# Respread of the attention-input layer norm inside the first FFN: later statistics and scaling, and transposes moved to the next chunk's start in the D1/D2 banks

A Trainium2 kernel in raw Bass, reviewed for correctness before it was run.

## The reference

~~~python
import numpy as np
import jax
import jax.numpy as jnp
def _softmax(x, axis=-1):
    return jax.nn.softmax(x, axis=axis)
def _gelu(x):
    return jax.nn.gelu(x, approximate=True)
def _silu(x):
    return jax.nn.silu(x)
def _sigmoid(x):
    return jax.nn.sigmoid(x)
def _layernorm(x, axis=-1, eps=1e-05):
    m = jnp.mean(x, axis=axis, keepdims=True)
    v = jnp.var(x, axis=axis, keepdims=True)
    return (x - m) / jnp.sqrt(v + eps)
def _scatter_add(tgt, idx, src, axis=0):
    return tgt.at[idx].add(src)
def _segment_sum(src, seg, n):
    return jax.ops.segment_sum(src, seg, n)
kernel_name = 'mk_macaron_d1_jaxref_r8_b83ca2'
def setup_inputs(seed: int=0):
    np.random.seed(seed)
    _w = jnp.asarray
    def _L0_attn_setup():
        import jax, jax.numpy as jnp
        import numpy as np
        MIN_TIMESCALE = 1.0
        MAX_TIMESCALE = 10000.0
        def llama_rope(x):
            B, S, N, H = x.shape
            half = H // 2
            fraction = 2.0 * jnp.arange(0, half, dtype=jnp.float32) / H
            timescale = MIN_TIMESCALE * (MAX_TIMESCALE / MIN_TIMESCALE) ** fraction
            position = jnp.arange(S, dtype=jnp.float32)[None, :, None, None]
            sinusoid = position / timescale[None, None, None, :]
            sin, cos = (jnp.sin(sinusoid), jnp.cos(sinusoid))
            xr = x.astype(jnp.float32).reshape(B, S, N, half, 2)
            x1, x2 = (xr[..., 0], xr[..., 1])
            r1 = x1 * cos - x2 * sin
            r2 = x2 * cos + x1 * sin
            out = jnp.stack((r1, r2), axis=-1).reshape(B, S, N, H)
            return out.astype(x.dtype)
        key = jax.random.key(seed)
        kx, kq, kk, kv, ko = jax.random.split(key, 5)
        B, S, D, N, H = (4, 256, 256, 16, 128)
        x = jax.random.normal(kx, (B, S, D), dtype=jnp.float32)
        wq = jax.random.normal(kq, (D, N, H), dtype=jnp.float32) / np.sqrt(D)
        wk = jax.random.normal(kk, (D, N, H), dtype=jnp.float32) / np.sqrt(D)
        wv = jax.random.normal(kv, (D, N, H), dtype=jnp.float32) / np.sqrt(D)
        wo = jax.random.normal(ko, (N, H, D), dtype=jnp.float32) / np.sqrt(N * H)
        return {'x': x, 'wq': wq, 'wk': wk, 'wv': wv, 'wo': wo}
    _L0_attn_in = _L0_attn_setup()
    def _L0_ffn_setup():
        import jax, jax.numpy as jnp
        import numpy as np
        NUM_EXPERTS = 8
        TOP_K = 2
        LORA_ALPHA = 2.0
        LORA_RANK = 16
        D_MODEL = 256
        D_HIDDEN = 704
        key = jax.random.key(seed)
        ks = jax.random.split(key, 11)
        B, S, D, H, E, R = (2, 128, D_MODEL, D_HIDDEN, NUM_EXPERTS, LORA_RANK)
        sd = 1.0 / np.sqrt(D)
        sh = 1.0 / np.sqrt(H)
        x = jax.random.normal(ks[0], (B, S, D), jnp.float32)
        gate_w = jax.random.normal(ks[1], (E, D), jnp.float32) * sd
        w_up = jax.random.normal(ks[2], (H, D), jnp.float32) * sd
        w_gate = jax.random.normal(ks[3], (H, D), jnp.float32) * sd
        w_down = jax.random.normal(ks[4], (D, H), jnp.float32) * sh
        up_A = jax.random.normal(ks[5], (E, R, D), jnp.float32) * sd
        up_B = jax.random.normal(ks[6], (E, H, R), jnp.float32) * 0.02
        gate_A = jax.random.normal(ks[7], (E, R, D), jnp.float32) * sd
        gate_B = jax.random.normal(ks[8], (E, H, R), jnp.float32) * 0.02
        down_A = jax.random.normal(ks[9], (E, R, H), jnp.float32) * sh
        down_B = jax.random.normal(ks[10], (E, D, R), jnp.float32) * 0.02
        return {'x': x, 'gate_w': gate_w, 'w_up': w_up, 'w_gate': w_gate, 'w_down': w_down, 'up_A': up_A, 'up_B': up_B, 'gate_A': gate_A, 'gate_B': gate_B, 'down_A': down_A, 'down_B': down_B}
    _L0_ffn_in = _L0_ffn_setup()
    _d = {'L0_attn_x': _L0_attn_in['x'], 'L0_attn_wq': _L0_attn_in['wq'], 'L0_attn_wk': _L0_attn_in['wk'], 'L0_attn_wv': _L0_attn_in['wv'], 'L0_attn_wo': _L0_attn_in['wo'], 'L0_ffn_gate_w': _L0_ffn_in['gate_w'], 'L0_ffn_w_up': _L0_ffn_in['w_up'], 'L0_ffn_w_gate': _L0_ffn_in['w_gate'], 'L0_ffn_w_down': _L0_ffn_in['w_down'], 'L0_ffn_up_A': _L0_ffn_in['up_A'], 'L0_ffn_up_B': _L0_ffn_in['up_B'], 'L0_ffn_gate_A': _L0_ffn_in['gate_A'], 'L0_ffn_gate_B': _L0_ffn_in['gate_B'], 'L0_ffn_down_A': _L0_ffn_in['down_A'], 'L0_ffn_down_B': _L0_ffn_in['down_B']}
    _x0 = _d['L0_attn_x']
    _d['L0_attn_x'] = jax.random.normal(jax.random.fold_in(jax.random.key(seed), 1), (2, 1024, 256), dtype=_x0.dtype)
    del _x0
    return _d
def reference(L0_attn_x, L0_attn_wq, L0_attn_wk, L0_attn_wv, L0_attn_wo, L0_ffn_gate_w, L0_ffn_w_up, L0_ffn_w_gate, L0_ffn_w_down, L0_ffn_up_A, L0_ffn_up_B, L0_ffn_gate_A, L0_ffn_gate_B, L0_ffn_down_A, L0_ffn_down_B):
    def _L0_attn_ref(x, wq, wk, wv, wo):
        import jax, jax.numpy as jnp
        import numpy as np
        MIN_TIMESCALE = 1.0
        MAX_TIMESCALE = 10000.0
        def llama_rope(x):
            B, S, N, H = x.shape
            half = H // 2
            fraction = 2.0 * jnp.arange(0, half, dtype=jnp.float32) / H
            timescale = MIN_TIMESCALE * (MAX_TIMESCALE / MIN_TIMESCALE) ** fraction
            position = jnp.arange(S, dtype=jnp.float32)[None, :, None, None]
            sinusoid = position / timescale[None, None, None, :]
            sin, cos = (jnp.sin(sinusoid), jnp.cos(sinusoid))
            xr = x.astype(jnp.float32).reshape(B, S, N, half, 2)
            x1, x2 = (xr[..., 0], xr[..., 1])
            r1 = x1 * cos - x2 * sin
            r2 = x2 * cos + x1 * sin
            out = jnp.stack((r1, r2), axis=-1).reshape(B, S, N, H)
            return out.astype(x.dtype)
        q = jnp.einsum('bsd,dnh->bsnh', x, wq)
        k = jnp.einsum('bsd,dnh->bsnh', x, wk)
        v = jnp.einsum('bsd,dnh->bsnh', x, wv)
        q = llama_rope(q)
        k = llama_rope(k)
        head_dim = q.shape[-1]
        q = q / jnp.sqrt(jnp.asarray(head_dim, q.dtype))
        S = q.shape[1]
        logits = jnp.einsum('bqnh,bknh->bnqk', q, k)
        causal = jnp.tril(jnp.ones((S, S), dtype=bool))
        logits = jnp.where(causal[None, None, :, :], logits, jnp.asarray(-1e+30, logits.dtype))
        probs = jax.nn.softmax(logits.astype(jnp.float32), axis=-1).astype(v.dtype)
        attn = jnp.einsum('bnqk,bknh->bqnh', probs, v)
        return jnp.einsum('bqnh,nhd->bqd', attn, wo)
    def _L0_ffn_ref(x, gate_w, w_up, w_gate, w_down, up_A, up_B, gate_A, gate_B, down_A, down_B):
        import jax, jax.numpy as jnp
        import numpy as np
        NUM_EXPERTS = 8
        TOP_K = 2
        LORA_ALPHA = 2.0
        LORA_RANK = 16
        D_MODEL = 256
        D_HIDDEN = 704
        B, S, D = x.shape
        H = w_up.shape[0]
        gate_logits = jnp.einsum('bsd,ed->bse', x, gate_w)
        topw, sel = jax.lax.top_k(gate_logits, TOP_K)
        topw = jax.nn.softmax(topw.astype(jnp.float32), axis=1).astype(x.dtype)
        xt = x.reshape(-1, D)
        wf = topw.reshape(-1, TOP_K)
        sf = sel.reshape(-1, TOP_K)
        base_up = xt @ w_up.T
        base_gate = xt @ w_gate.T
        mixed_h = jnp.zeros((xt.shape[0], H), x.dtype)
        lora_down = jnp.zeros_like(xt)
        for e in range(NUM_EXPERTS):
            c = jnp.sum(jnp.where(sf == e, wf, 0.0), axis=1)
            lo_up = LORA_ALPHA * (xt @ up_A[e].T @ up_B[e].T)
            lo_gate = LORA_ALPHA * (xt @ gate_A[e].T @ gate_B[e].T)
            h_e = jax.nn.silu(base_up + lo_up) * (base_gate + lo_gate)
            ch = c[:, None] * h_e
            mixed_h = mixed_h + ch
            lora_down = lora_down + LORA_ALPHA * (ch @ down_A[e].T @ down_B[e].T)
        out = mixed_h @ w_down.T + lora_down
        return out.reshape(B, S, D)
    x = L0_attn_x
    x = x + 0.5 * _L0_ffn_ref(_layernorm(x, axis=-1), L0_ffn_gate_w, L0_ffn_w_up, L0_ffn_w_gate, L0_ffn_w_down, L0_ffn_up_A, L0_ffn_up_B, L0_ffn_gate_A, L0_ffn_gate_B, L0_ffn_down_A, L0_ffn_down_B)
    x = x + _L0_attn_ref(_layernorm(x, axis=-1), L0_attn_wq, L0_attn_wk, L0_attn_wv, L0_attn_wo)
    x = x + 0.5 * _L0_ffn_ref(_layernorm(x, axis=-1), L0_ffn_gate_w, L0_ffn_w_up, L0_ffn_w_gate, L0_ffn_w_down, L0_ffn_up_A, L0_ffn_up_B, L0_ffn_gate_A, L0_ffn_gate_B, L0_ffn_down_A, L0_ffn_down_B)
    return x
_drawn_inputs = setup_inputs
def setup_inputs(seed=0):
    import zlib
    import numpy as np
    out = dict(_drawn_inputs(seed))
    spreads = {}
    factors = {'L0_ffn_gate_w': 8.0,
     'L0_ffn_w_up': 8.0,
     'L0_ffn_w_gate': 8.0,
     'L0_ffn_w_down': 7.872,
     'L0_ffn_up_A': 8.0,
     'L0_ffn_up_B': 8.0,
     'L0_ffn_gate_A': 8.0,
     'L0_ffn_gate_B': 8.0,
     'L0_ffn_down_A': 8.0,
     'L0_ffn_down_B': 8.0}
    for name, (base, spread) in spreads.items():
        noise = np.random.default_rng([zlib.crc32(name.encode()), seed]).standard_normal(out[name].shape)
        drawn = base * np.exp(spread * noise) if base else spread * noise
        out[name] = jnp.asarray(drawn.astype(out[name].dtype))
    for name, factor in factors.items():
        out[name] = (out[name] * factor).astype(out[name].dtype)
    return out
~~~

## The kernel before

This version passed the check below.

Parts that the change does not touch are left out, as marked.

~~~python
from contextlib import ExitStack
import numpy as np
import concourse.bass as bass
from concourse import mybir
ALU = mybir.AluOpType
ACT = mybir.ActivationFunctionType
AX = mybir.AxisListType
F32 = mybir.dt.float32
F32R = mybir.dt.float32r
BF16 = mybir.dt.bfloat16
U32 = mybir.dt.uint32
I32 = mybir.dt.int32
ds = bass.ds
P = 128
BATCH, SEQ, D = 2, 1024, 256
TOKENS = BATCH * SEQ
TILES = TOKENS // P
SEQ_TILES = SEQ // P
KT = D // P
CHUNK = 512
CHUNKS = TOKENS // CHUNK
CT = CHUNK // P
HEADS, HD = 16, 128
PAIRS = HEADS // 2
EXPERTS, RANK, HIDDEN = 8, 16, 704
ER = EXPERTS * RANK
FULL = HIDDEN // P
TAIL = HIDDEN - FULL * P
HT = FULL + 1
ALPHA = 2.0
EPS = 1e-5
SCALE = 1.0 / float(np.sqrt(np.float32(HD)))
MASKED = -1e30
HUGE = 3.0e38
BASE_TILES = 2 * FULL + 1
LORA_TILES = 2 * FULL + 2
OFF_A = 0
OFF_ROUTE = OFF_A + KT * 2 * ER
OFF_BASE = OFF_ROUTE + KT * EXPERTS
OFF_LORA = OFF_BASE + KT * BASE_TILES * P
OFF_DOWN_A = OFF_LORA + LORA_TILES * P
OFF_DOWN = OFF_DOWN_A + HT * ER
OFF_DOWN_B = OFF_DOWN + HT * D
FFN_COLS = OFF_DOWN_B + D
EARLY_SPLITS = 6
PIECES = 5
PIECE = FFN_COLS // PIECES
SPLITS = 2 * PIECES
SPLIT = FFN_COLS // SPLITS
assert SPLIT * SPLITS == FFN_COLS
MASK_ROWS = 4 * EXPERTS
ROUTE_CHAIN, ROUTE_MAX, ROUTE_SHIFTED, ROUTE_SUMMED = 12, 6, 7, 8
EX_M1, EX_CM1, EX_M2, EX_CM2, EX_C1, EX_C2 = range(6)
EX_COLS = 6 * P
BU, BG, L0, L1, D1, D2, OUT0, OUT1 = range(8)
SPREAD_BANKS = [BU, D1, D2, BU, D1, D2]
LN_BANKS = [(BU, BG), (L0, L1), (D1, D2), (OUT0, OUT1)]
LOGIT_BANKS = [BU, BG, D2, BU]
TURNED_BANKS = [D1, D1, D1, OUT0]
T_BANK, PV_BANK, MISC_BANK = 4, 6, 7
UNITS = 4
STEPS = UNITS * SEQ_TILES
T_LAG, PV_LAG, OUT_LAG = 2, 5, 8
ROPE_LAG = 2
DRAIN_STEPS = OUT_LAG + 1
EARLY_NORMS = 3
STATS_AT, STATS_STEP = [-11, -6, 6], [1, 1, 0]
NORM_AT, TURN_AT = [-1, 2, 7], [2, 3, 8]
SPLIT_AT, DRAIN_SPLITS = 3, 5
GROUPS_AT = [0, 1, 2, 3, 4, 6, 8, 10]
UNIT_GROUPS = 12
KINDS = ["v", "k", "q", "o"]
RAW_OF = {"k": 0, "q": 1, "v": 2, "o": 2}
# ... lines 74 to 81 left out
def build(nc, x_in, ffn_w, expand_w, attn_w, rope_w, out):
    with ExitStack() as ctx:
        def sem(name):
            return ctx.enter_context(nc.semaphore(name))
        def sbuf(stack, name, shape, dt=F32):
            return stack.enter_context(nc.sbuf_tensor(name, shape, dt))
# ... lines 88 to 98 left out
        ps = ctx.enter_context(nc.psum_tensor("ps", [P, 8, 512], F32))
# ... lines 100 to 240 left out
        stored = sem("stored")
        def need(eng, semaphore, count):
            if not isinstance(count, int) or count > 0:
                eng.wait_ge(semaphore, count)
        def low(eng, dst, src, high):
            return eng.tensor_tensor(dst, src, high.bitcast(F32), ALU.subtract)
        def logitsT(c):
# ... lines 248 to 334 left out
        def _(sp):
# ... lines 336 to 366 left out
            with sp.Fori(0, CHUNKS) as c:
                sp.wait_ge(x_updated, 2 * c + (2 * CHUNKS + 2))
                sp.dma_start(out_view[c], chunk_tiles(c)).then_inc(stored, 16)
            sp.wait_ge(stored, 16 * CHUNKS)
        @block.gpsimd
        def _(pool):
# ... lines 373 to 378 left out
            pool.affine_select(out=causal[:, SEQ - P:], in_=causal[:, SEQ - P:], compare_op=ALU.is_ge,
                               fill=MASKED, base=0, pattern=[[-1, P]], channel_multiplier=1)\
                .then_inc(consts_made, 1)
            def layer_norm(n, k=0):
                pool.wait_ge(ln_var, n + 1)
                pool.tensor_tensor(rstd[:, k], var_eps[:, k], minus_half[:], ALU.pow).then_inc(ln_rstd, 1)
            def split_ffn(f, n):
                pool.wait_ge(w_high, SPLITS * f + n + 1)
# ... lines 387 to 395 left out
            def ffn_chunk(g, c, f, first):
                for s in range(2):
                    pool.wait_ge(um_high, 4 * g + 3 + s)
                    if s == 0:
                        need(pool, lora_done, 22 * g)
                    low(pool, um_l[:, 2 + s], (up_act, hid)[s][:, 1], um_h[:, 2 + s])\
                        .then_inc(um_ready2, 1)
                for m in range(HT):
                    rows = P if m < FULL else TAIL
                    for j in range(2 if m < FULL else 1):
                        pool.wait_ge(hid_high, 12 * g + 2 * m + j + 1)
                        low(pool, hid_l[0:rows, m % 2, j], hid[0:rows, j], hid_h[0:rows, m % 2, j])\
                            .then_inc(hid_ready, 1)
                        if m == 0 and j == 0 and f == 0 and not first:
                            layer_norm(c + 3)
                    if m < FULL:
                        pool.wait_ge(mixed_high, 6 * g + m + 1)
                        low(pool, mixed_l[:, m % 2], mixed[:], mixed_h[:, m % 2]).then_inc(mixed_ready, 1)
            def ffn(f):
                if f == 0:
                    for c in range(CHUNKS):
                        layer_norm(c, c % 2)
                        if c == CHUNKS - 2:
                            split_ffn(f, 0)
                else:
                    layer_norm(2 * CHUNKS + EARLY_NORMS, EARLY_NORMS % 2)
                    pool.wait_ge(y_added, 8 * PAIRS)
                pool.iota(expert_i[:], pattern=[[1, EXPERTS]], base=0, channel_multiplier=0).then_inc(route_whole, 1)
                for n in range(1 if f == 0 else DRAIN_SPLITS, EARLY_SPLITS):
                    split_ffn(f, n)
                router(f)
                for n in range(EARLY_SPLITS, SPLITS):
                    split_ffn(f, n)
                ffn_chunk(4 * f, 0, f, True)
                with pool.Fori(1, CHUNKS) as c:
                    ffn_chunk(c + 4 * f, c, f, False)
            def rope_sin(index, ch):
                pool.wait_ge(proj_swapped, index + 1)
                need(pool, proj_rot, index)
                pool.tensor_tensor(rot_sin[:], swapped[:], rope[:, 1, 512 * ch:512 * ch + 512], ALU.mult)\
                    .then_inc(proj_sin, 1)
            def attention(p, first, last):
                for t in range(STEPS + (DRAIN_STEPS if last else 0)):
                    q, s = tile_at(p, t - 1)
                    if s < STEPS and not (first and t == 0):
                        n = P * (s % SEQ_TILES + 1)
                        pool.wait_ge(inv_done, STEPS * q + s + 1)
                        pool.nop(nofuse=True)
                        pool.tensor_scalar(probs[s % 4][:, 0:n], probs[s % 4][:, 0:n], inv_sum[:, s % 4:s % 4 + 1], 1.0,
                                           ALU.mult, ALU.mult).then_inc(probs_ready, 1)
# ... lines 446 to 451 left out
                    if last:
                        for c in range(EARLY_NORMS):
                            if t == STEPS + STATS_AT[c] + CT * STATS_STEP[c] + 1:
                                layer_norm(2 * CHUNKS + c, c % 2)
                        if 0 <= t - STEPS - SPLIT_AT - 1 < DRAIN_SPLITS:
                            split_ffn(1, t - STEPS - SPLIT_AT - 1)
            ffn(0)
            pool.wait_ge(rope_loaded, 16)
            for k in range(4):
                rope_sin(k, k // 2)
                if k == 0:
                    layer_norm(2 * CHUNKS - 1)
            for i in range(2):
                pool.memset(pT_h[i][:, 0, 0:P].bitcast(F32), 0.0)
                last_zero = pool.memset(pT_l[i][:, 0, 0:P].bitcast(F32), 0.0)
            last_zero.then_inc(zeroed, 1)
            attention(0, True, False)
            with pool.Fori(1, PAIRS - 1) as p:
                attention(p, False, False)
            attention(PAIRS - 1, False, True)
            ffn(1)
        @block.scalar
        def _(act):
# ... lines 475 to 478 left out
            def keep_logits(f, c):
                act.wait_ge(logitsT_done, 4 * f + c + 1)
                act.activation(logitsT(c), ps[0:EXPERTS, LOGIT_BANKS[c], :], ACT.Copy).then_inc(logitsT_kept, 1)
            def layer_norm_high(n, c, banks=(OUT0, OUT1)):
                for kt in range(KT):
                    act.wait_ge(xn_turned, KT * n + (kt + 1))
                    act.activation(xnT_h[:, kt, chunk_cols(c)], ps[:, banks[kt], :], ACT.Copy)\
                        .then_inc(xn_high, 1)
            def ffn_chunk(g, c, f, first):
                act.wait_ge(mask_turned, g + 1)
                act.activation(maskT_h[:], ps[:, BU, :], ACT.Copy).then_inc(mask_high, 1)
                for e in range(EX_C2 + 1):
                    act.wait_ge(spread_done, 6 * g + e + 1)
                    act.activation(spread[:, e], ps[:, SPREAD_BANKS[e], :], ACT.Copy).then_inc(spread_kept, 1)
                    for s in ((), (), (), (0,), (1,), (2, 3))[e]:
                        act.wait_ge(um_raw, 4 * g + s + 1)
                        act.activation(um_h[:, s], (up_act, hid)[s % 2][:, s // 2], ACT.Copy).then_inc(um_high, 1)
                for m in range(HT):
# ... lines 497 to 500 left out
                    else:
                        need(act, up_summed, 12 * g)
                    act.activation(base_up[0:rows, m % 2], ps[0:rows, BU, :], ACT.Copy).then_inc(base_up_kept, 1)
                    for j in range(2):
                        act.wait_ge(up_summed, 12 * g + 2 * m + j + 1)
                        act.activation(up_act[0:rows, j], up_act[0:rows, j], ACT.Silu).then_inc(up_act_done, 1)
                        if f == 0 and not first and (m, j) == (1, 1):
                            layer_norm_high(c + 3, c - 1)
                        act.wait_ge(hid_done, 12 * g + 2 * m + j + 1)
                        act.activation(hid_h[0:rows, m % 2, j], hid[0:rows, j], ACT.Copy).then_inc(hid_high, 1)
                    act.wait_ge(mixed_done, 6 * g + m + 1)
                    act.activation(mixed_h[0:rows, m % 2], mixed[0:rows], ACT.Copy).then_inc(mixed_high, 1)
                act.wait_ge(dm_raw, g + 1)
                act.activation(dm_h[:], base_gate[:, 0], ACT.Copy).then_inc(dm_high, 1)
            def ffn(f):
                if f == 0:
                    for c in range(CHUNKS):
                        layer_norm_high(c, c, LN_BANKS[c])
                        for n in range(2 * c, 2 * c + 2):
                            split_ffn(f, n)
                        if c > 0:
                            keep_logits(f, c - 1)
                else:
                    layer_norm_high(2 * CHUNKS + EARLY_NORMS - 1, EARLY_NORMS - 1, LN_BANKS[EARLY_NORMS - 1])
                    act.wait_ge(y_added, 8 * PAIRS)
                    for c in range(EARLY_NORMS):
                        keep_logits(f, c)
                    for n in range(DRAIN_SPLITS, EARLY_SPLITS):
                        split_ffn(f, n)
                    layer_norm_high(2 * CHUNKS + EARLY_NORMS, EARLY_NORMS, LN_BANKS[EARLY_NORMS])
                keep_logits(f, CHUNKS - 1)
                for n in range(2 * CHUNKS if f == 0 else EARLY_SPLITS, SPLITS):
                    split_ffn(f, n)
                act.wait_ge(expand_loaded, 16 * (f + 1))
                act.activation(expand[:].rearrange("p a b -> p (a b)"), expand_raw[:], ACT.Copy).then_inc(expand_ready, 1)
                act.wait_ge(route_chain, ROUTE_CHAIN * f + ROUTE_SHIFTED)
                act.activation(route[:], route[:], ACT.Exp).then_inc(route_exp, 1)
                act.activation(table_scratch[:], minus_half[:, 0:1], ACT.Silu)
                ffn_chunk(4 * f, 0, f, True)
                with act.Fori(1, CHUNKS) as c:
                    ffn_chunk(c + 4 * f, c, f, False)
            def split_pair(kind, p):
                act.wait_ge(wa_loaded[kind], 16 * (p + 1))
                if kind in "kq":
                    need(act, proj_done, 16 * p - (kind == "k"))
                elif kind == "v":
                    need(act, v_done, 8 * p)
                else:
                    need(act, y_done, 8 * p)
                act.activation(wa_h[kind][:].rearrange("p a b -> p (a b)"), w_raw[RAW_OF[kind]][:], ACT.Copy)\
                    .then_inc(wa_high[kind], 1)
            def swap_halves(index, bank=MISC_BANK):
                act.wait_ge(proj_cos, index + 1)
                need(act, proj_sin, index)
                act.activation(swapped[0:64], ps[64:128, bank, :], ACT.Copy)
                act.activation(swapped[64:128], ps[0:64, bank, :], ACT.Copy).then_inc(proj_swapped, 1)
# ... lines 557 to 565 left out
            def attention(p, first, last):
                for t in range(STEPS + (DRAIN_STEPS if last else 0)):
# ... lines 568 to 582 left out
                    if chunk:
                        u, c, index, _, _ = chunk
                        dst = oA_h[:, 256 * c:256 * c + 256] if u % 2 == 0 else oB_h[:, c % 2]
                        act.wait_ge(pv_done, index + 1)
                        act.activation(dst, ps[:, PV_BANK, 0:256], ACT.Copy).then_inc(o_high, 1)
                    side = side_work(p, t, first, last)
                    if side and side[0] == "v":
# ... lines 590 to 622 left out
            for k in range(4):
# ... lines 624 to 628 left out
                if k == 1:
                    layer_norm_high(2 * CHUNKS - 1, CHUNKS - 1)
            attention(0, True, False)
            with act.Fori(1, PAIRS - 1) as p:
                attention(p, False, False)
            attention(PAIRS - 1, False, True)
            ffn(1)
        @block.vector
        def _(dve):
            def layer_norm_stats(n, c, k=0):
                for tt in range(CT):
                    tile_stats(c, tt, k, tt == CT - 1)
                aggregate(n, k)
            def tile_stats(c, tt, k, is_last):
                ins = dve.bn_stats(stats[:, k, tt, :], x_sb[:, ds(CT * c + tt, 1), :].rearrange("p a d -> p (a d)"))
                if is_last:
                    ins.then_inc(ln_stats, 1)
            def aggregate(n, k):
                dve.wait_ge(ln_stats, n + 1)
                dve.nop(nofuse=True)
                for tt in range(CT):
                    ins = dve.bn_aggr(mean_var[:, k, tt, :], stats[:, k, tt, :])
                ins.then_inc(ln_aggr, 1)
                dve.wait_ge(ln_aggr, n + 1)
                dve.tensor_scalar(var_eps[:, k], mean_var[:, k, :, 1], EPS, None, ALU.add).then_inc(ln_var, 1)
            def layer_norm(n, c, k=0, dst=xn, ahead=0):
                dve.wait_ge(ln_rstd, n + 1)
                need(dve, xn_turned, KT * (n - ahead))
                for tt in range(CT):
                    ins = dve.tensor_scalar(dst[:, tt, :], x_sb[:, ds(CT * c + tt, 1), :].rearrange("p a d -> p (a d)"),
                                            mean_var[:, k, tt, 0:1], rstd[:, k, tt:tt + 1], ALU.subtract, ALU.mult)
                ins.then_inc(xn_ready, 1)
            def layer_norm_low(n, c, banks=(OUT0, OUT1)):
                for kt in range(KT):
                    dve.wait_ge(xn_high, KT * n + (kt + 1))
                    low(dve, xnT_l[:, kt, chunk_cols(c)], ps[:, banks[kt], :], xnT_h[:, kt, chunk_cols(c)])\
                        .then_inc(xnT_ready, 1)
            def router(f):
                steps = [ROUTE_CHAIN * f]
# ... lines 668 to 675 left out
                def spread_over(v, b):
                    return v[:, None, 2 * b:2 * b + 2].to_broadcast([P, SEQ_TILES, 2])
                for n, tiles in enumerate((range(TILES - CT), range(TILES - CT, TILES))):
                    dve.wait_ge(logits_ready, 2 * f + n + 1)
                    for tile in tiles:
                        ins = dve.max(top8[:, tile, :], logits(tile))
                    link(ins)
                    for tile in tiles:
                        ins = dve.max_index(top_at[:, tile, :], top8[:, tile, :], logits(tile))
                    link(ins)
# ... lines 686 to 718 left out
            def update_x(g, c, f):
                for k in range(2):
                    dve.wait_ge(out_done, 2 * g + (k + 1))
                    tiles = x_sb[:, ds(CT * c + 2 * k, 2), :].rearrange("p a d -> p (a d)")
                    dve.scalar_tensor_tensor(out=tiles, in0=ps[:, OUT0 + k, :], scalar=0.5, in1=tiles,
                                             op0=ALU.mult, op1=ALU.add).then_inc(x_updated, 1)
            def ffn_chunk(g, c, f, first):
                need(dve, mask_turned, g)
                dve.tensor_copy(cm_pad[:, :, 0:MASK_ROWS], cm[:, ds(CT * c, CT), :]).then_inc(cm_padded, 1)
                dve.wait_ge(mask_high, g + 1)
                low(dve, maskT_l[:], ps[:, BU, :], maskT_h[:]).then_inc(mask_ready, 1)
                dve.wait_ge(low_rank, 2 * g + 2)
                for s in range(4):
                    dve.wait_ge(spread_kept, 6 * g + s + 1)
                    dst = (up_act, hid)[s % 2][:, s // 2]
                    dve.tensor_tensor(dst, ps[:, L0 + s % 2, :], spread[:, s], ALU.mult).then_inc(um_raw, 1)
                for s in range(2):
                    dve.wait_ge(um_high, 4 * g + s + 1)
                    low(dve, um_l[:, s], (up_act, hid)[s][:, 0], um_h[:, s]).then_inc(um_ready1, 1)
                if not first:
                    update_x(g - 1, c - 1, f)
                for m in range(HT):
# ... lines 741 to 750 left out
                    for j in range(2):
# ... lines 752 to 761 left out
                        dve.wait_ge(base_gate_kept, 12 * g + 2 * m + j + 1)
                        need(dve, hid_ready, 11 * g if m == 0 else 11 * g + 2 * m + j - 1)
                        if m > 0:
                            dve.wait_ge(mixed_done, 6 * g + m)
                        dve.tensor_tensor(hid[0:rows, j], gate_src, base_gate[0:rows, j], ALU.add).then_inc(gate_summed, 1)
                        dve.wait_ge(up_act_done, 12 * g + 2 * m + j + 1)
                        dve.wait_ge(gate_summed, 12 * g + 2 * m + j + 1)
                        dve.tensor_tensor(hid[0:rows, j], up_act[0:rows, j], hid[0:rows, j], ALU.mult).then_inc(hid_done, 1)
                        if f == 0 and not first and (m, j) == (0, 0):
                            dve.wait_ge(x_updated, 2 * g)
                            dve.nop(nofuse=True)
                            layer_norm_stats(c + 3, c - 1)
                        if f == 0 and not first and (m, j) == (1, 1):
                            layer_norm_low(c + 3, c - 1)
                    need(dve, mixed_ready, 5 * g + m)
                    dve.wait_ge(hid_done, 12 * g + 2 * m + 2)
                    dve.tensor_tensor(mixed[0:rows], hid[0:rows, 0], hid[0:rows, 1], ALU.add).then_inc(mixed_done, 1)
                    if m == FULL:
                        dve.wait_ge(hid_high, 12 * g + 12)
                        low(dve, hid_l[0:rows, m % 2, 1], hid[0:rows, 1], hid_h[0:rows, m % 2, 1]).then_inc(tail_ready, 1)
                        dve.wait_ge(mixed_high, 6 * g + 6)
                        low(dve, mixed_l[0:rows, m % 2], mixed[0:rows], mixed_h[0:rows, m % 2]).then_inc(tail_ready, 1)
                    if m == 0 and f == 0 and not first:
                        layer_norm(c + 3, c - 1)
                dve.wait_ge(down_a_done, g + 1)
                for j in range(2):
                    ins = dve.tensor_tensor(base_gate[:, j], ps[:, D1 + j, :], spread[:, (EX_M1, EX_M2)[j]], ALU.mult)
                ins.then_inc(dm_parts, 1)
                dve.wait_ge(dm_parts, g + 1)
                dve.tensor_tensor(base_gate[:, 0], base_gate[:, 0], base_gate[:, 1], ALU.add).then_inc(dm_raw, 1)
                dve.wait_ge(dm_high, g + 1)
                low(dve, dm_l[:], base_gate[:, 0], dm_h[:]).then_inc(dm_ready, 1)
            def ffn(f):
                if f == 0:
                    dve.memset(cm_pad[:], 0.0)
                    for c in range(CHUNKS + 1):
                        if c < CHUNKS:
                            dve.wait_ge(x_loaded[c], 16)
                            if c == 0:
                                dve.wait_ge(consts_made, 5)
                            layer_norm_stats(c, c, c % 2)
                        if c > 0:
                            layer_norm(c - 1, c - 1, (c - 1) % 2, xn_of(c - 1), min(c - 1, 1))
                        if c > 1:
                            layer_norm_low(c - 2, c - 2, LN_BANKS[c - 2])
                else:
                    dve.wait_ge(y_added, 8 * PAIRS)
                    dve.nop(nofuse=True)
                    last = 2 * CHUNKS + EARLY_NORMS
                    layer_norm_stats(last, EARLY_NORMS, EARLY_NORMS % 2)
                    dve.memset(cm_pad[:], 0.0)
                    layer_norm_low(last - 1, EARLY_NORMS - 1, LN_BANKS[EARLY_NORMS - 1])
                    layer_norm(last, EARLY_NORMS, EARLY_NORMS % 2, xn_of(EARLY_NORMS), 1)
                layer_norm_low(8 * f + CHUNKS - 1, CHUNKS - 1, LN_BANKS[CHUNKS - 1])
                router(f)
                ffn_chunk(4 * f, 0, f, True)
                with dve.Fori(1, CHUNKS) as c:
                    ffn_chunk(c + 4 * f, c, f, False)
                update_x(4 * f + 3, CHUNKS - 1, f)
            def split_pair(kind, p):
                dve.wait_ge(wa_high[kind], p + 1)
                low(dve, wa_l[kind][:].rearrange("p a b -> p (a b)"), w_raw[RAW_OF[kind]][:],
                    wa_h[kind][:].rearrange("p a b -> p (a b)")).then_inc(wa_ready[kind], 1)
            def rope_cos(index, k, bank=MISC_BANK):
                dve.wait_ge(proj_done, index + 1)
                need(dve, proj_ready, index - 1)
                dve.tensor_tensor(rot[:, k % 2], ps[:, bank, :], rope[:, 0, 512 * (k // 2):512 * (k // 2) + 512],
                                  ALU.mult).then_inc(proj_cos, 1)
# ... lines 830 to 862 left out
            def attention(p, first, last):
                for t in range(STEPS + (DRAIN_STEPS if last else 0)):
                    y = out_of_step(p, t, OUT_LAG + 1, first)
                    if y:
# ... lines 867 to 869 left out
                        need(dve, y_added, index - 3)
                        dve.tensor_tensor(tiles, ps[:, MISC_BANK, :], tiles, ALU.add).then_inc(y_added, 1)
                    turn = rotation_to_end(p, t, first, last)
                    if turn:
# ... lines 874 to 924 left out
            rope_cos(0, 0, 0)
            dve.wait_ge(x_updated, 2 * CHUNKS)
            layer_norm_stats(2 * CHUNKS - 1, CHUNKS - 1)
            rope_cos(1, 1, 1)
# ... lines 929 to 947 left out
        def _(pe):
            def product(dst, w, x, start, stop, skip=False):
                pe.matmul(dst, w[0], x[0], start=start, stop=False, skip_group_check=skip)
                pe.matmul(dst, w[0], x[1], start=False, stop=False, skip_group_check=skip)
                return pe.matmul(dst, w[1], x[0], start=False, stop=stop, skip_group_check=skip)
            def xnT(kt, cols):
                return xnT_h[:, kt, cols], xnT_l[:, kt, cols]
            def layer_norm(n, src=xn, banks=(OUT0, OUT1)):
                pe.wait_ge(xn_ready, n + 1)
                for kt in range(KT):
                    if banks == (OUT0, OUT1):
                        need(pe, xnT_ready, KT * n - (KT - 1) + kt)
                    for tt in range(CT):
                        ins = pe.transpose(ps[:, banks[kt], P * tt:P * tt + P], src[:, tt, P * kt:P * kt + P], ident[:])
                    ins.then_inc(xn_turned, 1)
            def router_logits(f, c):
                pe.wait_ge(w_ready, SPLITS * f + 1)
                pe.wait_ge(xnT_ready, KT * (8 * f + c + 1))
                if c == 3:
                    pe.wait_ge(logitsT_kept, 4 * f + 1)
                for kt in range(KT):
                    product(ps[:, LOGIT_BANKS[c], :], (w_route(w_h, kt), w_route(w_l, kt)), xnT(kt, chunk_cols(c)), kt == 0, False)
                    ins = pe.matmul(ps[:, LOGIT_BANKS[c], :], w_route(w_l, kt), xnT_l[:, kt, chunk_cols(c)], start=False,
                                    stop=(kt == KT - 1))
                ins.then_inc(logitsT_done, 1)
            def turn_logits(f, chunks):
                for c in chunks:
                    pe.wait_ge(logitsT_kept, 4 * f + c + 1)
                    for tt in range(CT):
                        at = EXPERTS * (CT * c + tt)
                        ins = pe.transpose(ps[:, TURNED_BANKS[c], at:at + EXPERTS], logitsT(c)[:, P * tt:P * tt + P],
                                           ident[0:EXPERTS, 0:EXPERTS])
                ins.then_inc(logits_ready, 1)
            def down_b(g):
                pe.wait_ge(dm_ready, g + 1)
                for tt in range(CT):
                    cols = slice(P * tt, P * tt + P)
                    ins = product(ps[:, OUT0 + tt // 2, D * (tt % 2):D * (tt % 2) + D], (dm_h[:, cols], dm_l[:, cols]),
                                  (w_down_b(w_h), w_down_b(w_l)), False, True, skip=True)
                    if tt % 2 == 1:
                        ins.then_inc(out_done, 1)
            def low_rank_products(g, c, gates=(0, 1)):
                need(pe, up_summed, 12 * g)
                need(pe, gate_summed, 12 * g)
                for gate in gates:
                    for kt in range(KT):
                        ins = product(ps[:, L0 + gate, :], (w_a(w_h, kt, gate), w_a(w_l, kt, gate)),
                                      xnT(kt, chunk_cols(c)), kt == 0, kt == KT - 1)
                    ins.then_inc(low_rank, 1)
            def ffn_chunk(g, c, f, first):
                cols = chunk_cols(c)
                def base(bank, tile):
                    for kt in range(KT):
                        ins = product(ps[:, bank, :], (w_base(w_h, kt, tile), w_base(w_l, kt, tile)), xnT(kt, cols),
                                      kt == 0, kt == KT - 1)
                    ins.then_inc(base_done, 1)
                if first:
                    base(BG, FULL)
                else:
                    low_rank_products(g, c)
                pe.wait_ge(cm_padded, g + 1)
                need(pe, base_up_kept, 6 * g)
                need(pe, base_gate_kept, 12 * g)
                for tt in range(CT):
                    ins = pe.transpose(ps[:, BU, P * tt:P * tt + P], cm_pad[:, tt, :], ident[:])
                ins.then_inc(mask_turned, 1)
                if not first:
                    base(BG, FULL)
                pe.wait_ge(mask_ready, g + 1)
                for e in range(EX_C2 + 1):
                    bank = SPREAD_BANKS[e]
                    if e >= 3:
                        pe.wait_ge(spread_kept, 6 * g + e - 2)
                    pe.matmul(ps[:, bank, :], expand[:, e], maskT_h[:], start=True, stop=False)
                    pe.matmul(ps[:, bank, :], expand[:, e], maskT_l[:], start=False, stop=True).then_inc(spread_done, 1)
                def lora(bank, tile, s, start=True, stop=True):
                    return product(ps[:, bank, :], (w_lora(w_h, tile), w_lora(w_l, tile)), (um_h[:, s], um_l[:, s]), start, stop)
                def down_a(m, j):
# ... lines 1026 to 1029 left out
                    if m == 0 and j == 0:
                        pe.wait_ge(spread_kept, 6 * g + 6)
                    return product(ps[:, D1 + j, :], (w_down_a(w_h, m), w_down_a(w_l, m)),
                                   (hid_h[:, m % 2, j], hid_l[:, m % 2, j]), m == 0, m == HT - 1)
                def down(m):
                    if m < FULL:
                        pe.wait_ge(mixed_ready, 5 * g + m + 1)
                    else:
                        pe.wait_ge(tail_ready, 2 * g + 2)
                    if m == 0:
                        if f == 0:
                            pe.wait_ge(xnT_ready, KT * CHUNKS if first else KT * (c + 4))
                        elif first:
                            pe.wait_ge(xnT_ready, 3 * KT * CHUNKS)
                        else:
                            pe.wait_ge(x_updated, 2 * g)
                    for tt in range(CT):
                        tok = slice(P * tt, P * tt + P)
                        product(ps[:, OUT0 + tt // 2, D * (tt % 2):D * (tt % 2) + D],
                                (mixed_h[:, m % 2, tok], mixed_l[:, m % 2, tok]),
                                (w_down(w_h, m), w_down(w_l, m)), m == 0 and tt % 2 == 0, False, skip=True)
                for m in range(HT):
                    if m == 0:
# ... lines 1053 to 1055 left out
                    if m < FULL:
                        base(BU, m)
                        if m > 0:
                            pe.wait_ge(base_gate_kept, 12 * g + 2 * m)
                            base(BG, FULL + m)
                        elif not first:
                            down_b(g - 1)
                        if m >= 2:
# ... lines 1064 to 1073 left out
                            lora(L0, m, 2 * j).then_inc(lora_done, 1)
                            if m > 0 or j > 0:
                                pe.wait_ge(gate_summed, 12 * g + 2 * m + j)
                            lora(L1, FULL + m, 2 * j + 1).then_inc(lora_done, 1)
                            if m > 0:
                                down_a(m - 1, j)
                        if m == 1 and f == 0 and not first:
                            layer_norm(c + 3)
                    else:
                        base(BU, 2 * FULL)
                        down(m - 2)
                        for j in range(2):
                            pe.wait_ge((up_summed, gate_summed)[j], 12 * g + 2 * m)
                            lora(L0 + j, 2 * FULL, 2 * j, True, False)
                            lora(L0 + j, 2 * FULL + 1, 2 * j + 1, False, True).then_inc(lora_done, 1)
                            down_a(m - 1, j)
                down(HT - 2)
# ... lines 1091 to 1093 left out
            def ffn(f):
                if f == 0:
                    pe.wait_ge(consts_made, 5)
                if f == 0:
                    for c in range(CHUNKS):
                        layer_norm(c, xn_of(c), LN_BANKS[c])
                        if c > 0:
                            router_logits(f, c - 1)
                else:
                    for c in range(EARLY_NORMS):
                        router_logits(f, c)
                    pe.wait_ge(y_added, 8 * PAIRS)
                    layer_norm(2 * CHUNKS + EARLY_NORMS, xn_of(EARLY_NORMS), LN_BANKS[EARLY_NORMS])
                turn_logits(f, range(CHUNKS - 1))
                router_logits(f, CHUNKS - 1)
                low_rank_products(4 * f, 0, (0,))
                turn_logits(f, range(CHUNKS - 1, CHUNKS))
                low_rank_products(4 * f, 0, (1,))
                pe.wait_ge(w_ready, SPLITS * f + EARLY_SPLITS)
                pe.wait_ge(expand_ready, f + 1)
                ffn_chunk(4 * f, 0, f, True)
                with pe.Fori(1, CHUNKS) as c:
                    ffn_chunk(c + 4 * f, c, f, False)
                down_b(4 * f + 3)
            bank_user = [None]
            def misc_bank_free():
                if bank_user[0]:
                    kind, index = bank_user[0]
                    pe.wait_ge({"proj": proj_swapped, "v": v_ready, "o": y_added}[kind], index + 1)
                else:
                    pe.wait_ge(xnT_ready, KT * 2 * CHUNKS)
            def project(index, u, k, bank=MISC_BANK):
                kind = "kq"[k % 2]
# ... lines 1127 to 1129 left out
                if bank == MISC_BANK:
                    misc_bank_free()
                    bank_user[0] = "proj", index
                for kt in range(KT):
                    w = (h[:, kt, HD * head:HD * head + HD], l[:, kt, HD * head:HD * head + HD])
                    ins = product(ps[:, bank, :], w, xnT(kt, cols), kt == 0, kt == KT - 1)
                ins.then_inc(proj_done, 1)
            def values(index, b, k):
                misc_bank_free()
                for half in range(2):
                    tok = SEQ * b + P * (2 * k + half)
                    for kt in range(KT):
                        ins = product(ps[:, MISC_BANK, 256 * half:256 * half + 256], xnT(kt, slice(tok, tok + P)),
                                      (wa_h["v"][:, kt, :], wa_l["v"][:, kt, :]), kt == 0, kt == KT - 1)
# ... lines 1144 to 1295 left out
def kernel(**inputs):
# ... lines 1297 to 1309 left out
    args = [nc.dram_tensor(n, a.shape, mybir.dt.from_np(a.dtype), kind="ExternalInput").ap() for n, a in arrays.items()]
    out = nc.dram_tensor("out", (TOKENS, D), F32, kind="ExternalOutput").ap()
# ... lines 1312 to 1315 left out
~~~

## The change

In the first FFN, each chunk also layer-normalises the previous chunk for attention. That work used to crowd blocks m=0 and m=1 and borrow OUT0/OUT1 before the down product. The new version spreads the statistics, aggregation and scaling over blocks 2 to 4. It transposes the result at the start of the following chunk into D1/D2, which are idle there, between the two low-rank products. Chunk 1 is peeled because it has nothing to turn yet, and the last turn follows the loop.

~~~diff
--- before.py
+++ after.py
@@ -405,9 +405,9 @@
                     for j in range(2 if m < FULL else 1):
                         pool.wait_ge(hid_high, 12 * g + 2 * m + j + 1)
                         low(pool, hid_l[0:rows, m % 2, j], hid[0:rows, j], hid_h[0:rows, m % 2, j])\
                             .then_inc(hid_ready, 1)
-                        if m == 0 and j == 0 and f == 0 and not first:
+                        if f == 0 and not first and (m, j) == (3, 0):
                             layer_norm(c + 3)
                     if m < FULL:
                         pool.wait_ge(mixed_high, 6 * g + m + 1)
                         low(pool, mixed_l[:, m % 2], mixed[:], mixed_h[:, m % 2]).then_inc(mixed_ready, 1)
@@ -426,9 +426,11 @@
                 router(f)
                 for n in range(EARLY_SPLITS, SPLITS):
                     split_ffn(f, n)
                 ffn_chunk(4 * f, 0, f, True)
-                with pool.Fori(1, CHUNKS) as c:
+                if f == 0:
+                    ffn_chunk(1, 1, f, False)
+                with pool.Fori(2 - f, CHUNKS) as c:
                     ffn_chunk(c + 4 * f, c, f, False)
             def rope_sin(index, ch):
                 pool.wait_ge(proj_swapped, index + 1)
                 need(pool, proj_rot, index)
@@ -483,9 +485,11 @@
                 for kt in range(KT):
                     act.wait_ge(xn_turned, KT * n + (kt + 1))
                     act.activation(xnT_h[:, kt, chunk_cols(c)], ps[:, banks[kt], :], ACT.Copy)\
                         .then_inc(xn_high, 1)
-            def ffn_chunk(g, c, f, first):
+            def ffn_chunk(g, c, f, first, turns=False):
+                if turns:
+                    layer_norm_high(c + 2, c - 2, (D1, D2))
                 act.wait_ge(mask_turned, g + 1)
                 act.activation(maskT_h[:], ps[:, BU, :], ACT.Copy).then_inc(mask_high, 1)
                 for e in range(EX_C2 + 1):
                     act.wait_ge(spread_done, 6 * g + e + 1)
@@ -503,10 +507,8 @@
                     act.activation(base_up[0:rows, m % 2], ps[0:rows, BU, :], ACT.Copy).then_inc(base_up_kept, 1)
                     for j in range(2):
                         act.wait_ge(up_summed, 12 * g + 2 * m + j + 1)
                         act.activation(up_act[0:rows, j], up_act[0:rows, j], ACT.Silu).then_inc(up_act_done, 1)
-                        if f == 0 and not first and (m, j) == (1, 1):
-                            layer_norm_high(c + 3, c - 1)
                         act.wait_ge(hid_done, 12 * g + 2 * m + j + 1)
                         act.activation(hid_h[0:rows, m % 2, j], hid[0:rows, j], ACT.Copy).then_inc(hid_high, 1)
                     act.wait_ge(mixed_done, 6 * g + m + 1)
                     act.activation(mixed_h[0:rows, m % 2], mixed[0:rows], ACT.Copy).then_inc(mixed_high, 1)
@@ -536,10 +538,14 @@
                 act.wait_ge(route_chain, ROUTE_CHAIN * f + ROUTE_SHIFTED)
                 act.activation(route[:], route[:], ACT.Exp).then_inc(route_exp, 1)
                 act.activation(table_scratch[:], minus_half[:, 0:1], ACT.Silu)
                 ffn_chunk(4 * f, 0, f, True)
-                with act.Fori(1, CHUNKS) as c:
-                    ffn_chunk(c + 4 * f, c, f, False)
+                if f == 0:
+                    ffn_chunk(1, 1, f, False)
+                with act.Fori(2 - f, CHUNKS) as c:
+                    ffn_chunk(c + 4 * f, c, f, False, f == 0)
+                if f == 0:
+                    layer_norm_high(2 * CHUNKS - 2, CHUNKS - 2, (D1, D2))
             def split_pair(kind, p):
                 act.wait_ge(wa_loaded[kind], 16 * (p + 1))
                 if kind in "kq":
                     need(act, proj_done, 16 * p - (kind == "k"))
@@ -650,15 +656,17 @@
                     ins = dve.bn_aggr(mean_var[:, k, tt, :], stats[:, k, tt, :])
                 ins.then_inc(ln_aggr, 1)
                 dve.wait_ge(ln_aggr, n + 1)
                 dve.tensor_scalar(var_eps[:, k], mean_var[:, k, :, 1], EPS, None, ALU.add).then_inc(ln_var, 1)
-            def layer_norm(n, c, k=0, dst=xn, ahead=0):
-                dve.wait_ge(ln_rstd, n + 1)
-                need(dve, xn_turned, KT * (n - ahead))
-                for tt in range(CT):
+            def layer_norm(n, c, k=0, dst=xn, ahead=0, tiles=range(CT)):
+                if tiles[0] == 0:
+                    dve.wait_ge(ln_rstd, n + 1)
+                    need(dve, xn_turned, KT * (n - ahead))
+                for tt in tiles:
                     ins = dve.tensor_scalar(dst[:, tt, :], x_sb[:, ds(CT * c + tt, 1), :].rearrange("p a d -> p (a d)"),
                                             mean_var[:, k, tt, 0:1], rstd[:, k, tt:tt + 1], ALU.subtract, ALU.mult)
-                ins.then_inc(xn_ready, 1)
+                if tiles[-1] == CT - 1:
+                    ins.then_inc(xn_ready, 1)
             def layer_norm_low(n, c, banks=(OUT0, OUT1)):
                 for kt in range(KT):
                     dve.wait_ge(xn_high, KT * n + (kt + 1))
                     low(dve, xnT_l[:, kt, chunk_cols(c)], ps[:, banks[kt], :], xnT_h[:, kt, chunk_cols(c)])\
@@ -721,11 +729,24 @@
                     dve.wait_ge(out_done, 2 * g + (k + 1))
                     tiles = x_sb[:, ds(CT * c + 2 * k, 2), :].rearrange("p a d -> p (a d)")
                     dve.scalar_tensor_tensor(out=tiles, in0=ps[:, OUT0 + k, :], scalar=0.5, in1=tiles,
                                              op0=ALU.mult, op1=ALU.add).then_inc(x_updated, 1)
-            def ffn_chunk(g, c, f, first):
+            def norm_before(g, c, m, j):
+                if m == 2:
+                    if j == 0:
+                        dve.wait_ge(x_updated, 2 * g)
+                        dve.nop(nofuse=True)
+                    for tt in (2 * j, 2 * j + 1):
+                        tile_stats(c - 1, tt, 0, tt == CT - 1)
+                if (m, j) == (3, 0):
+                    aggregate(c + 3, 0)
+                if m == 4:
+                    layer_norm(c + 3, c - 1, tiles=range(2 * j, 2 * j + 2))
+            def ffn_chunk(g, c, f, first, turns=False):
                 need(dve, mask_turned, g)
                 dve.tensor_copy(cm_pad[:, :, 0:MASK_ROWS], cm[:, ds(CT * c, CT), :]).then_inc(cm_padded, 1)
+                if turns:
+                    layer_norm_low(c + 2, c - 2, (D1, D2))
                 dve.wait_ge(mask_high, g + 1)
                 low(dve, maskT_l[:], ps[:, BU, :], maskT_h[:]).then_inc(mask_ready, 1)
                 dve.wait_ge(low_rank, 2 * g + 2)
                 for s in range(4):
@@ -766,24 +787,18 @@
                         dve.tensor_tensor(hid[0:rows, j], gate_src, base_gate[0:rows, j], ALU.add).then_inc(gate_summed, 1)
                         dve.wait_ge(up_act_done, 12 * g + 2 * m + j + 1)
                         dve.wait_ge(gate_summed, 12 * g + 2 * m + j + 1)
                         dve.tensor_tensor(hid[0:rows, j], up_act[0:rows, j], hid[0:rows, j], ALU.mult).then_inc(hid_done, 1)
-                        if f == 0 and not first and (m, j) == (0, 0):
-                            dve.wait_ge(x_updated, 2 * g)
-                            dve.nop(nofuse=True)
-                            layer_norm_stats(c + 3, c - 1)
-                        if f == 0 and not first and (m, j) == (1, 1):
-                            layer_norm_low(c + 3, c - 1)
+                        if f == 0 and not first:
+                            norm_before(g, c, m, j)
                     need(dve, mixed_ready, 5 * g + m)
                     dve.wait_ge(hid_done, 12 * g + 2 * m + 2)
                     dve.tensor_tensor(mixed[0:rows], hid[0:rows, 0], hid[0:rows, 1], ALU.add).then_inc(mixed_done, 1)
                     if m == FULL:
                         dve.wait_ge(hid_high, 12 * g + 12)
                         low(dve, hid_l[0:rows, m % 2, 1], hid[0:rows, 1], hid_h[0:rows, m % 2, 1]).then_inc(tail_ready, 1)
                         dve.wait_ge(mixed_high, 6 * g + 6)
                         low(dve, mixed_l[0:rows, m % 2], mixed[0:rows], mixed_h[0:rows, m % 2]).then_inc(tail_ready, 1)
-                    if m == 0 and f == 0 and not first:
-                        layer_norm(c + 3, c - 1)
                 dve.wait_ge(down_a_done, g + 1)
                 for j in range(2):
                     ins = dve.tensor_tensor(base_gate[:, j], ps[:, D1 + j, :], spread[:, (EX_M1, EX_M2)[j]], ALU.mult)
                 ins.then_inc(dm_parts, 1)
@@ -814,10 +829,14 @@
                     layer_norm(last, EARLY_NORMS, EARLY_NORMS % 2, xn_of(EARLY_NORMS), 1)
                 layer_norm_low(8 * f + CHUNKS - 1, CHUNKS - 1, LN_BANKS[CHUNKS - 1])
                 router(f)
                 ffn_chunk(4 * f, 0, f, True)
-                with dve.Fori(1, CHUNKS) as c:
-                    ffn_chunk(c + 4 * f, c, f, False)
+                if f == 0:
+                    ffn_chunk(1, 1, f, False)
+                with dve.Fori(2 - f, CHUNKS) as c:
+                    ffn_chunk(c + 4 * f, c, f, False, f == 0)
+                if f == 0:
+                    layer_norm_low(2 * CHUNKS - 2, CHUNKS - 2, (D1, D2))
                 update_x(4 * f + 3, CHUNKS - 1, f)
             def split_pair(kind, p):
                 dve.wait_ge(wa_high[kind], p + 1)
                 low(dve, wa_l[kind][:].rearrange("p a b -> p (a b)"), w_raw[RAW_OF[kind]][:],
@@ -993,9 +1012,12 @@
                     for kt in range(KT):
                         ins = product(ps[:, L0 + gate, :], (w_a(w_h, kt, gate), w_a(w_l, kt, gate)),
                                       xnT(kt, chunk_cols(c)), kt == 0, kt == KT - 1)
                     ins.then_inc(low_rank, 1)
-            def ffn_chunk(g, c, f, first):
+            def turn_before(n, g):
+                pe.wait_ge(dm_parts, g)
+                layer_norm(n, xn, (D1, D2))
+            def ffn_chunk(g, c, f, first, turns=False):
                 cols = chunk_cols(c)
                 def base(bank, tile):
                     for kt in range(KT):
                         ins = product(ps[:, bank, :], (w_base(w_h, kt, tile), w_base(w_l, kt, tile)), xnT(kt, cols),
@@ -1003,9 +1025,12 @@
                     ins.then_inc(base_done, 1)
                 if first:
                     base(BG, FULL)
                 else:
-                    low_rank_products(g, c)
+                    low_rank_products(g, c, (0,))
+                    if turns:
+                        turn_before(c + 2, g)
+                    low_rank_products(g, c, (1,))
                 pe.wait_ge(cm_padded, g + 1)
                 need(pe, base_up_kept, 6 * g)
                 need(pe, base_gate_kept, 12 * g)
                 for tt in range(CT):
@@ -1015,8 +1040,10 @@
                     base(BG, FULL)
                 pe.wait_ge(mask_ready, g + 1)
                 for e in range(EX_C2 + 1):
                     bank = SPREAD_BANKS[e]
+                    if turns and e == 1:
+                        pe.wait_ge(xnT_ready, KT * (c + 3))
                     if e >= 3:
                         pe.wait_ge(spread_kept, 6 * g + e - 2)
                     pe.matmul(ps[:, bank, :], expand[:, e], maskT_h[:], start=True, stop=False)
                     pe.matmul(ps[:, bank, :], expand[:, e], maskT_l[:], start=False, stop=True).then_inc(spread_done, 1)
@@ -1036,12 +1063,10 @@
                         pe.wait_ge(mixed_ready, 5 * g + m + 1)
                     else:
                         pe.wait_ge(tail_ready, 2 * g + 2)
                     if m == 0:
-                        if f == 0:
-                            pe.wait_ge(xnT_ready, KT * CHUNKS if first else KT * (c + 4))
-                        elif first:
-                            pe.wait_ge(xnT_ready, 3 * KT * CHUNKS)
+                        if first:
+                            pe.wait_ge(xnT_ready, (2 * f + 1) * KT * CHUNKS)
                         else:
                             pe.wait_ge(x_updated, 2 * g)
                     for tt in range(CT):
                         tok = slice(P * tt, P * tt + P)
@@ -1076,10 +1101,8 @@
                                 pe.wait_ge(gate_summed, 12 * g + 2 * m + j)
                             lora(L1, FULL + m, 2 * j + 1).then_inc(lora_done, 1)
                             if m > 0:
                                 down_a(m - 1, j)
-                        if m == 1 and f == 0 and not first:
-                            layer_norm(c + 3)
                     else:
                         base(BU, 2 * FULL)
                         down(m - 2)
                         for j in range(2):
@@ -1111,10 +1134,14 @@
                 low_rank_products(4 * f, 0, (1,))
                 pe.wait_ge(w_ready, SPLITS * f + EARLY_SPLITS)
                 pe.wait_ge(expand_ready, f + 1)
                 ffn_chunk(4 * f, 0, f, True)
-                with pe.Fori(1, CHUNKS) as c:
-                    ffn_chunk(c + 4 * f, c, f, False)
+                if f == 0:
+                    ffn_chunk(1, 1, f, False)
+                with pe.Fori(2 - f, CHUNKS) as c:
+                    ffn_chunk(c + 4 * f, c, f, False, f == 0)
+                if f == 0:
+                    turn_before(2 * CHUNKS - 2, CHUNKS)
                 down_b(4 * f + 3)
             bank_user = [None]
             def misc_bank_free():
                 if bank_user[0]:
~~~

## The check

The check is the build for the chip, then a run in the instruction-level simulator with its race detector on. The run must end, and the outputs must be finite and agree with the reference within bounds. The ways it can end:

A. it passes
B. a data race: two accesses to the same memory (SBUF, PSUM or DRAM) that nothing orders, a PSUM bank conflict among them
C. a semaphore race: a wait that different increments can meet, or an increment or clear that is not ordered with a wait and can change what the wait sees
D. deadlock or hang: instructions wait on each other for ever, whether the build finds the cycle, the simulator stops, or the run times out
E. NaN or inf turns up in an output or on the way
F. wrong values: finite, but they differ from the reference by more than the check allows
G. a read of memory that was never written or still holds another tile's data, or an access out of bounds
H. the build refuses the kernel: no space, an operand or instruction that the hardware rules do not allow, or a check of the builder such as low-precision accumulation
I. the chip stops the program with an error

## The review, before the run

**Index bookkeeping.** Norms 0–3 feed the first FFN, 4–7 feed attention, and 8–11 feed the second FFN.
- Chunk c in 1..3 normalises chunk c-1 as n=c+3, giving n=4, 5, 6.
- Chunk c in 2..3 turns n=c+2 into columns c-2, giving n=4, 5.
- The tail `turn_before(2 * CHUNKS - 2, CHUNKS)` turns n=6 into chunk 2.
- Pool, ACT, DVE and PE all peel chunk 1 and run `Fori(2 - f, CHUNKS)`. For f=1 that is still 1..3, with `turns` false.

**D1/D2, the riskiest reuse.**
- The last reader is the DVE product that increments `dm_parts`. The increment sits on the j=1 instruction and the queue is in order, so it covers the D1 read too. `pe.wait_ge(dm_parts, g)` asks for 2, 3 and finally 4, which are the counts after chunks 1, 2 and 3.
- The `down_a` groups are closed by then, so no accumulation is open in these banks.
- ACT waits `xn_turned` per bank. DVE waits `xn_high` per bank before its own read, so the two never read one bank together.
- The next PE write is spread e=1. It waits `xnT_ready >= KT * (c + 3)`, which is 10 and 12, exactly the count after n=4 and n=5.
- After the tail turn, the norm 7 transposes wait `KT * n - (KT - 1) + kt`, which is 13 and 14. That covers n=6 before attention uses bank 4.

**OUT0/OUT1.** The norm no longer passes through them. `down(0)` now waits `x_updated >= 2 * g`, which is the DVE evacuation of the previous chunk. For a first chunk the wait `(2 * f + 1) * KT * CHUNKS` gives 8 and 24, as before. The `start=True` in `down(0)` still clears the bank.

**xn.** It now stays live from m=4 into the next chunk. DVE's rewrite waits `xn_turned >= KT * n`: 10 for n=5, 12 for n=6. The wait is on the first half and `xn_ready` on the second, so one increment per norm remains.

**Statistics.**
- `x_updated >= 2 * g` precedes the first `tile_stats`, and only tile 3 increments `ln_stats`. `aggregate` keeps its `ln_stats` and `ln_aggr` waits.
- Pool's power moves to (3, 0), the block where DVE produces `ln_var`. DVE at (3, 1) needs 11g+6 of `hid_ready`, already met by pool's (2, 1), so the two do not wait on each other.
- DVE consumes `ln_rstd` at m=4. `var_eps`, `rstd` and `mean_var` are rewritten only after the previous norm has used them.

**Deadlock at a chunk head.** PE runs low-rank 0, the turn, low-rank 1, then the mask transposes. ACT runs the high copy, then the mask copy. DVE pads `cm`, runs the low subtract, then the mask low. The turn needs only `dm_parts` and `xn_ready` from the previous chunk, and `cm_padded` precedes DVE's wait on ACT. There is no cycle. At the tail, PE turns and then runs `down_b(3)`, matching DVE's low subtract followed by `update_x`.

**xnT columns.** Chunk c-2 was last read by PE two chunks earlier, and `xn_turned` orders ACT and DVE after that. The first attention projections should need only chunks 0 and 1, and PE waited for 12 in chunk 3. Chunk 2 is covered by the norm 7 wait.

**Other checks.** `low_rank` still counts two per chunk. The new arguments match their signatures. The arithmetic per element is unchanged.

**Least trusted.** The attention prologue and the SBUF allocation are not shown. An early use of bank 4 or of chunk 2 there, or `xn` sharing storage with FFN scratch, would break the argument. The visible prologue uses banks 0 and 1 before norm 7. The visible norm steps move later, so a hidden waiter on a norm semaphore would be delayed, not released early.

Chances: A 90%, B 4%, C 1%, D 2%, E 0.5%, F 1%, G 0.5%, H 0.8%, I 0.2%.

Forecast: A.

## The result

The version passed the check.

## Which parts matter

Each of these was run through the same check:

- the change without its part at lines 1040 to 1116 (from `if f == 0:`) of the kernel before: deadlocked ("DeadlockException: Deadlock detected! / simulate(): machine quiescent with 16 timeline(s) still parked — deadlock: /   core 0 I-12062: parked on SemWait { wait: SyncWait { sync_type: semaphore, id: 118, ant_name: Some("xn_ready"), wait_mode: sem_ge_reg, wait_value: None, wait_reg: Some("PE_tmp_7349") }, receive_overhead_ns: 12 }")

## Why

**Producer and consumer moved together.** In the kernel before, DVE scaled the norm after block m=0 and PE turned it at the end of block m=1. Now DVE finishes `xn` only at m=4, j=1, through `layer_norm(c + 3, c - 1, tiles=range(2 * j, 2 * j + 2))`, so PE's turn has to come after its own products for m=4, and D1/D2 hold `down_a` sums through the chunk's last block. The change puts it in the next chunk's head, or after the loop for n=6.

The run without the PE edits from line 1040 on shows that the old place no longer works. It brings back PE's `layer_norm(c + 3)` at the end of m=1, the plain `Fori(1, CHUNKS)` and the old OUT0/OUT1 wait. It deadlocked with PE parked on `xn_ready` against a register count.

- Waiter, in code order: PE at the end of block m=1, ahead of its own `base` and `lora` products for m=2 to 4.
- Holder: DVE's increment at m=4, behind its sums for m=2 and m=3, which read those products.
- Count: on trip c=1, n=4 asks for 5, and norms 0 to 3 have given 4.

So PE waits for DVE's m=4 and DVE cannot pass m=2. The DVE waits that close the cycle are partly in left-out lines, and the message prints only the PE timeline.

**D1/D2.** With these banks, PE's `layer_norm` skips the `xnT_ready` guard under `if banks == (OUT0, OUT1)`. Two other lines replace it.
- Before the turn, `pe.wait_ge(dm_parts, g)` asks for 2, 3 and 4, the counts after chunks 1, 2 and 3. Of the visible waits, `xn_ready` and `gate_summed` come too early to cover DVE's read of `ps[:, D1 + j, :]`. Without this line the transposes could overwrite D1/D2 during that read (not run).
- After the turn, spread e=1 waits `KT * (c + 3)`, that is 10 and 12, the counts once norms 4 and 5 are subtracted. This line may be redundant. DVE issues `layer_norm_low` ahead of the subtract that gives `mask_ready`, and PE waits on `mask_ready` first. No run drops it.

**Pool's power.** It moved to (3, 0), where `aggregate` now gives `ln_var`. Left at (0, 0), Pool would wait there having given `hid_ready` 11g+1. DVE at (1, 1) needs 11g+2 and stands before its own (3, 0), so the two would lock (not run).

**`xn` and the statistics.** `xn` now lives into the next chunk. DVE's rewrite waits `need(dve, xn_turned, KT * (n - ahead))`: 8, 10 and 12 for n=4, 5 and 6. The matching turns stand earlier in PE's code. The wait sits on the first half and the increment on the second, so there is one `xn_ready` per norm. An increment on both halves would leave `xn_ready` three too high after norms 4 to 6, so PE's later waits on it could pass early (not run). `dve.wait_ge(x_updated, 2 * g)` still precedes the first `tile_stats`.

**OUT0/OUT1.** The norm no longer passes through them in the chunk loop. For these banks `down(0)` therefore waits on `pe.wait_ge(x_updated, 2 * g)`, the evacuation of the previous chunk. First chunks keep 8 and 24.

**Trip counts.** For f=0 all four engines peel chunk 1 and run 2..3, and PE, ACT and DVE pass `turns` there. The tail calls use n=6 on PE, ACT and DVE alike, and columns 2 on ACT and DVE. Four early norms, three here and norm 7 give `xnT_ready` 16, the `KT * 2 * CHUNKS` in `misc_bank_free`.

**Not settled.** The one partial run removes several PE edits at once and shows that PE's side is needed. It tests neither D1/D2 guard by itself. PE's call for norm 7 is left out; ACT's use of the default banks suggests it takes OUT0/OUT1.

## On a chip

The Trainium skill's page "PSUM — Partial Sum Buffer" says that two engines on one bank and quadrant at once raise an error and spoil data; the pass covers the D1/D2 handover as simulated, and no chip run is shown. Whether the respread saves time rests on nothing shown.

## The review in hindsight

The forecast was right. The deciding step was the chunk-head check, "The turn needs only `dm_parts` and `xn_ready` from the previous chunk", together with the D1/D2 counts 2, 3, 4 and 10, 12. The partial run bears on the `xn_ready` half of it: with PE's turn back at m=1, that wait needs an increment from DVE's m=4 of the same chunk, and the kernel deadlocks.

One inference was weak: "a hidden waiter on a norm semaphore would be delayed, not released early". A delayed release is not harmless. In the partial run, the wait on a norm semaphore whose increment had moved later is what closed the cycle. The right test was whether each waiter stands, in its own engine's code, ahead of work that the new producer position needs. The review made that test for Pool at (3, 0) and for the chunk heads, but not as a general answer to its residual doubt.

Its check of the `xnT_ready` wait at e=1 was right; `mask_ready` may already imply that order.

## What to carry to other kernels

When a producer moves later in one engine's program, list every wait on its semaphore and look at what stands behind that wait in the waiting engine's code. If the wait needs the moved increment and the producer's new place depends on any of that work, the two engines deadlock, as the partial run shows. When such a step spans several engines, move all their parts together, and recount the semaphore for the peeled trip, the loop trips and the tail.
